# A change to a kernel

A Trainium2 kernel in Tile for eight cores. Each change is traced through the code before it is run; then its result is given, and at the end why.

## The inputs

From the reference program:

~~~python
kernel_name = 'mk_prb_d1_jaxref_r8_c7115a'
_drawn_inputs = setup_float32
def setup_float32(seed: int=0):
    np.random.seed(seed)
    _w = jnp.asarray
    def _L0_attn_setup():
        import jax, jax.numpy as jnp
        import numpy as np
        D_MODEL = 128
        NUM_HEADS = 16
        D_K = D_MODEL // NUM_HEADS
        ROPE_THETA = 10000.0
        def _apply_rope(t):
            S, dk = (t.shape[-2], t.shape[-1])
            inv_freq = 1.0 / ROPE_THETA ** (jnp.arange(0, dk, 2) / dk)
            angles = jnp.outer(jnp.arange(S), inv_freq)
            cos = jnp.repeat(jnp.cos(angles), 2, axis=-1).astype(t.dtype)
            sin = jnp.repeat(jnp.sin(angles), 2, axis=-1).astype(t.dtype)
            t_even = t[..., 0::2]
            t_odd = t[..., 1::2]
            t_rot = jnp.stack([-t_odd, t_even], axis=-1).reshape(t.shape)
            return t * cos + t_rot * sin
        key = jax.random.key(0)
        kx, kq, kk, kv, ko = jax.random.split(key, 5)
        B, S = (4, 256)
        std = (2.0 / (D_MODEL + D_MODEL)) ** 0.5
        def w(k):
            return jax.random.truncated_normal(k, -3.0, 3.0, (D_MODEL, D_MODEL), jnp.float32) * std
        return {'x': jax.random.normal(kx, (B, S, D_MODEL), jnp.float32), 'Wq': w(kq), 'Wk': w(kk), 'Wv': w(kv), 'Wo': w(ko)}
    _L0_attn_in = _L0_attn_setup()
    def _L0_ffn_setup():
        import jax, jax.numpy as jnp
        import numpy as np
        B, T, C, E, K, CAP, H = (8, 256, 128, 8, 2, 512, 512)
        key = jax.random.key(0)
        ks = jax.random.split(key, 6)
        s = 0.02
        return {'x': jax.random.normal(ks[0], (B, T, C), jnp.float32), 'rw1': s * jax.random.normal(ks[1], (C, H), jnp.float32), 'rb1': jnp.zeros((H,), jnp.float32), 'rw2': s * jax.random.normal(ks[2], (H, E), jnp.float32), 'rb2': jnp.zeros((E,), jnp.float32), 'ew1': s * jax.random.normal(ks[3], (E, C, H), jnp.float32), 'eb1': jnp.zeros((E, H), jnp.float32), 'ew2': s * jax.random.normal(ks[4], (E, H, C), jnp.float32), 'eb2': jnp.zeros((E, C), jnp.float32)}
    _L0_ffn_in = _L0_ffn_setup()
    _d = {'L0_attn_x': _L0_attn_in['x'], 'L0_attn_Wq': _L0_attn_in['Wq'], 'L0_attn_Wk': _L0_attn_in['Wk'], 'L0_attn_Wv': _L0_attn_in['Wv'], 'L0_attn_Wo': _L0_attn_in['Wo'], 'L0_ffn_rw1': _L0_ffn_in['rw1'], 'L0_ffn_rb1': _L0_ffn_in['rb1'], 'L0_ffn_rw2': _L0_ffn_in['rw2'], 'L0_ffn_rb2': _L0_ffn_in['rb2'], 'L0_ffn_ew1': _L0_ffn_in['ew1'], 'L0_ffn_eb1': _L0_ffn_in['eb1'], 'L0_ffn_ew2': _L0_ffn_in['ew2'], 'L0_ffn_eb2': _L0_ffn_in['eb2']}
    _x0 = _d['L0_attn_x']
    _d['L0_attn_x'] = jax.random.normal(jax.random.fold_in(jax.random.key(0), 1), (8, 512, 128), dtype=_x0.dtype)
    del _x0
    return _d
def setup_float32(seed=0):
    import zlib
    import numpy as np
    out = dict(_drawn_inputs(seed))
    spreads = {'L0_ffn_rb1': (0.0, 0.1),
     'L0_ffn_rb2': (0.0, 0.1),
     'L0_ffn_eb1': (0.0, 0.719),
     'L0_ffn_eb2': (0.0, 0.1)}
    factors = {}
    for name, (base, spread) in spreads.items():
        noise = np.random.default_rng([zlib.crc32(name.encode()), seed]).standard_normal(out[name].shape)
        drawn = base * np.exp(spread * noise) if base else spread * noise
        out[name] = jnp.asarray(drawn.astype(out[name].dtype))
    for name, factor in factors.items():
        out[name] = (out[name] * factor).astype(out[name].dtype)
    return out
def setup_inputs():
    return {k: jnp.asarray(v).astype(jnp.bfloat16) for k, v in setup_float32(0).items()}
~~~

## The kernel

This version passes the check below.

~~~python
from contextlib import ExitStack
import ml_dtypes
import numpy as np
import concourse.bass as bass
from concourse import mybir
from concourse.libnrt import PhysicalAddress, get_dma_mask_from_physical, logical_to_physical_core_id
F32 = mybir.dt.float32
BF = mybir.dt.bfloat16
AF = mybir.ActivationFunctionType
ALU = mybir.AluOpType
AX = mybir.AxisListType
GROUPS = [list(range(8))]
SCALE = 8 ** -0.5
NORM_LIMIT = 169.0
_A = [(m, 32 * m, 256) for m in range(8)]
_B = [(m, max(256, 32 * m), 512) for m in range(16)]
FILLS = [
    [_A[0], _A[1]],
    [_A[2], _A[3], _A[4]],
    [_A[5], _A[6], _A[7], _B[0]],
    [_B[1], _B[2]],
    [_B[3], _B[4]],
    [_B[5], _B[6]],
    [_B[7], _B[8]],
    [_B[9], _B[10], _B[15]],
    [_B[11], _B[12], _B[13], _B[14]],
]
ORDER = (
    "cV cV cA r2 r3 s g0 cV cA v v r4 cV s cV l cV l l l cA cV s l cV l l cV l cA v s cV l n02 cV l l cA l n03 s "
    "cV cA l l l l cA v s v v v cV s v g1 l l cA l l cA+ cA+ cV cA v v g2 cA+ l cA n12 l cA cV+ l n13 cA+ l cA "
    "cA b1 b2 l l z0 y0 l l y1 w0 z1 w1 "
).split()
def input_shard_spec():
    return {"L0_attn_x": (("core_a", "core_b", "hbm"), None, None)}
def _bf16_consts():
    p = np.arange(128)
    ident = np.eye(128)
    tri = (p[:, None] < p[None, :]).astype(np.float64)
    ones = np.ones((128, 128))
    caus = (np.arange(32)[None, :] >= (p % 32)[:, None]).astype(np.float64)
    bones = (p[:, None] // 32 == np.arange(32)[None, :] // 8).astype(np.float64)
    head = np.concatenate([ident, tri, ones, caus, bones, tri + ident], axis=1)
    inv_freq = 1.0 / 10000.0 ** (np.arange(0, 8, 2) / 8)
    ang = np.outer(np.arange(512), inv_freq)
    cos = np.repeat(np.cos(ang), 2, axis=-1).T
    sin = np.repeat(np.sin(ang), 2, axis=-1).T
    trig = np.concatenate([np.tile(cos, (16, 1)), np.tile(sin, (16, 1))], axis=1)
    big = 1e30
    negm = np.where(p[None, :] <= p[:, None], 0.0, -big)
    negc = np.where(np.arange(32)[None, :] >= (p % 32)[:, None], 0.0, -big)
    negsel = -((p % 32)[:, None] == (p // 32)[None, :]).astype(np.float64)
    blk = (p[:, None] // 8 == np.arange(16)[None, :]).astype(np.float64)
    safe = np.concatenate([negm, negc, negsel, blk], axis=1)
    return [a.astype(ml_dtypes.bfloat16) for a in (head, trig, safe)]
def _f32_consts():
    p = np.arange(128)
    hm = ((p % 32) // 8)[:, None] == np.arange(4)[None, :]
    hsel = p[:, None] == 8 * np.arange(16)[None, :]
    return np.concatenate([hm, np.full((128, 1), 1e-5), hsel], axis=1).astype(np.float32)
def kernel(tc, ins, outs):
    nc = tc.nc
    out = outs[0]
    pid = nc.sync.partition_id()
    headc, trigc, safec = _bf16_consts()
    d_safe = nc.inline_tensor(safec, name="c_safe")
    d_head = nc.inline_tensor(headc, name="c_head")
    d_trig = nc.inline_tensor(trigc, name="c_trig")
    d_f32 = nc.inline_tensor(_f32_consts(), name="c_f32")
    sel = (np.arange(8)[None, :] < np.arange(8)[:, None]).astype(np.float32)
    d_sel = nc.inline_tensor(sel, name="c_sel")
    with (
        tc.sbuf_pool(name="cst", bufs=1) as cp,
        tc.sbuf_pool(name="hgp", bufs=4) as hp,
        tc.sbuf_pool(name="pp", bufs=9) as pp,
        tc.psum_pool(name="psH", bufs=2) as psH,
        tc.psum_pool(name="psO", bufs=1) as psO,
        tc.psum_pool(name="psY", bufs=1) as psY,
        ExitStack() as late,
        tc.manual_schedule(),
    ):
        def sb(shape, dt, name):
            return cp.tile(shape, dt, name=name)
        attn_psum = ExitStack()
        psR = attn_psum.enter_context(tc.psum_pool(name="psR", bufs=4))
        V, A, G, T, SY = nc.vector, nc.scalar, nc.gpsimd, nc.tensor, nc.sync
        wa = sb([128, 1], F32, "wa")
        V.memset(wa[:], 0.0)
        A.activation(out=wa[:], in_=wa[:], func=AF.Sqrt)
        x_sb = sb([128, 4, 128], BF, "x_sb")
        SY.dma_start(out=x_sb[:], in_=ins["L0_attn_x"][:, :, :].rearrange("o (p t) c -> p (o t) c", t=4))
        cf = sb([128, 21], F32, "cf")
        A.dma_start(out=cf[:], in_=d_f32[:, :])
        chead = sb([128, 576], BF, "chead")
        A.dma_start(out=chead[:], in_=d_head[:, :])
        wq = sb([128, 4, 128], BF, "wq")
        wk = sb([128, 4, 128], BF, "wk")
        SY.dma_start(out=wq[:, 0, :], in_=ins["L0_attn_Wq"][:, :])
        SY.dma_start(out=wk[:, 0, :], in_=ins["L0_attn_Wk"][:, :])
        b9 = sb([9, 512], BF, "b9")
        SY.dma_start(out=b9[0:8, :], in_=ins["L0_ffn_eb1"][:, :])
        SY.dma_start(out=b9[8:9, :], in_=ins["L0_ffn_rb1"][:].rearrange("(o h) -> o h", o=1))
        rw1 = sb([128, 512], BF, "rw1")
        SY.dma_start(out=rw1[:], in_=ins["L0_ffn_rw1"][:, :])
        trig = sb([128, 2, 512], BF, "trig")
        A.dma_start(out=trig[:].rearrange("p a b -> p (a b)"), in_=d_trig[:, :])
        wv = sb([128, 128], BF, "wv")
        A.dma_start(out=wv[:], in_=ins["L0_attn_Wv"][:, :])
        rw2 = sb([128, 4, 8], BF, "rw2")
        SY.dma_start(out=rw2[:], in_=ins["L0_ffn_rw2"][:, :].rearrange("(p c) e -> p c e", c=4))
        w1 = sb([128, 8, 512], BF, "w1")
        w2 = sb([128, 8, 4, 128], BF, "w2")
        ew1, ew2 = ins["L0_ffn_ew1"], ins["L0_ffn_ew2"]
        def ld1(a, b):
            SY.dma_start(out=w1[:, a:b, :], in_=ew1[a:b, :, :].rearrange("e c h -> c e h"))
        def ld2(a, b):
            SY.dma_start(out=w2[:, a:b, :, :], in_=ew2[a:b, :, :].rearrange("e (p k) c -> p e k c", k=4))
        ld1(0, 2)
        rb2 = sb([128, 8], BF, "rb2")
        SY.dma_start(out=rb2[:], in_=ins["L0_ffn_rb2"][:].partition_broadcast(128))
        selt = sb([8, 1], F32, "selt")
        SY.dma_start(out=selt[:], in_=d_sel[bass.ds(pid, 1), :].rearrange("o r -> r o"))
        ld2(0, 2)
        ld1(2, 5)
        ld2(2, 5)
        ld1(5, 8)
        ld2(5, 8)
        wo = sb([128, 128], BF, "wo")
        SY.dma_start(out=wo[:], in_=ins["L0_attn_Wo"][:, :])
        eb2 = sb([8, 128], BF, "eb2")
        SY.dma_start(out=eb2[:], in_=ins["L0_ffn_eb2"][:, :])
        csafe = sb([128, 304], BF, "csafe")
        SY.dma_start(out=csafe[:], in_=d_safe[:, :])
        negm, negc, negsel, blk = csafe[:, 0:128], csafe[:, 128:160], csafe[:, 160:288], csafe[:, 288:304]
        ident, tri, ones = chead[:, 0:128], chead[:, 128:256], chead[:, 256:384]
        caus, bones, trieq = chead[:, 384:416], chead[:, 416:448], chead[:, 448:576]
        hmask = [cf[:, h : h + 1] for h in range(4)]
        eps = cf[:, 4:5]
        hsel = cf[:, 5:21]
        yps = psY.tile([128, 4, 128], F32, name="yps")
        ypsf = yps[:].rearrange("p t c -> p (t c)")
        od = psO.tile([128, 2, 256], F32, name="od")
        odf = od[:].rearrange("p a q -> p (a q)")
        wu = sb([128, 512], BF, "wu")
        V.memset(wu[:], 0.0)
        for i in range(9):
            T.matmul(ypsf, lhsT=wu[:, 0:128], rhs=wu[:], start=True, stop=True)
        vbd = sb([128, 16, 4, 32], BF, "vbd")
        V.memset(vbd[:], 0.0)
        for w in (wk, wq):
            G.tensor_scalar(out=w[:, 1, 0::2], in0=w[:, 0, 1::2], scalar1=-1.0, scalar2=None, op0=ALU.mult)
            G.tensor_copy(out=w[:, 1, 1::2], in_=w[:, 0, 0::2])
        self_ = sb([8, 128], F32, "self_")
        call = sb([8, 8], F32, "call")
        flags = sb([1, 8], F32, "flags")
        every = sb([128, 2, 8, 256], BF, "every")
        G.memset(every[:], 0.0)
        open_cc = ExitStack()
        cc = open_cc.enter_context(tc.collective(replica_groups=GROUPS, shared_outs=[call[:]], sems=1))
        st = sb([128, 4, 6], F32, "st")
        mv = sb([128, 4, 2], F32, "mv")
        sd = sb([128, 4], F32, "sd")
        rs = sb([128, 4], F32, "rs")
        xn = sb([128, 4, 128], BF, "xn")
        for t in range(4):
            V.bn_stats(out=st[:, t, :], in_=x_sb[:, t, :])
        for t in range(4):
            V.bn_aggr(out=mv[:, t, :], in_=st[:, t, :])
        A.activation(out=sd[:], in_=mv[:, :, 1], func=AF.Sqrt, bias=eps, scale=1.0)
        A.activation(out=wa[:], in_=wa[:], func=AF.Exp)
        V.reciprocal(out=rs[:], in_=sd[:])
        for t in range(4):
            V.tensor_scalar(out=xn[:, t, :], in0=x_sb[:, t, :], scalar1=mv[:, t, 0:1], scalar2=rs[:, t : t + 1],
                            op0=ALU.subtract, op1=ALU.mult)
        bT = sb([128, 4, 9], F32, "bT")
        for k in range(4):
            T.matmul(odf[:, 9 * k : 9 * k + 9], lhsT=b9[:, k::4], rhs=ident[0:9, 0:9], start=True, stop=True)
        A.copy(out=bT[:].rearrange("p k e -> p (k e)"), in_=odf[:, 0:36])
        xnat = sb([128, 128, 4], BF, "xnat")
        xnatf = xnat[:].rearrange("c p t -> c (p t)")
        for i in range(2):
            xT_ps = psH.tile([128, 2, 128], BF, name="xT_ps", tag="h")
            for t in range(2):
                T.transpose(xT_ps[:, t, :], xn[:, 2 * i + t, :], ident)
            dst = xnat[:, :, 2 * i : 2 * i + 2].rearrange("c p t -> c t p")
            if i == 0:
                A.copy(out=dst, in_=xT_ps[:])
            else:
                V.tensor_copy(out=dst, in_=xT_ps[:])
        rw1v = rw1[:].rearrange("c (p k) -> c p k", k=4)
        rh = sb([128, 4, 512], BF, "rh")
        T.matmul(odf, lhsT=wk[:, 0, :], rhs=xnatf, start=True, stop=True)
        T.matmul(ypsf, lhsT=wk[:, 1, :], rhs=xnatf, start=True, stop=True)
        rr = [psR.tile([128, 512], F32, name="r_ps", tag="r") for _ in range(4)]
        qa = psH.tile([128, 512], F32, name="qa", tag="h")
        qb = psH.tile([128, 512], F32, name="qb", tag="h")
        T.matmul(rr[0][:], lhsT=rw1v[:, :, 0], rhs=xnatf, start=True, stop=True)
        T.matmul(qa[:], lhsT=wq[:, 0, :], rhs=xnatf, start=True, stop=True)
        T.matmul(qb[:], lhsT=wq[:, 1, :], rhs=xnatf, start=True, stop=True)
        for k in range(1, 4):
            T.matmul(rr[k][:], lhsT=rw1v[:, :, k], rhs=xnatf, start=True, stop=True)
        for k in range(4):
            A.activation(out=rh[:, k, :], in_=rr[k][:], func=AF.Relu, bias=bT[:, k, 8:9], scale=1.0)
        for i in range(5):
            T.matmul(rr[0][:], lhsT=wu[:, 0:128], rhs=wu[:], start=True, stop=True)
        attn_psum.close()
        psS = attn_psum.enter_context(tc.psum_pool(name="psS", bufs=1, reuse_waits="tile"))
        qT = sb([128, 512], BF, "qT")
        kT = sb([128, 512], BF, "kT")
        kbd = sb([128, 16, 4, 32], BF, "kbd")
        kTv = kT[:].rearrange("p (m k) -> p m k", k=32)
        def rope(half):
            c = slice(256 * half, 256 * half + 256)
            ts = []
            for a, b in ((odf, ypsf), (qa[:], qb[:])):
                t1 = hp.tile([128, 256], BF, name="t1", tag="rope1")
                t2 = hp.tile([128, 256], BF, name="t2", tag="rope2")
                V.tensor_tensor(out=t1[:], in0=a[:, c], in1=trig[:, 0, c], op=ALU.mult)
                V.tensor_tensor(out=t2[:], in0=b[:, c], in1=trig[:, 1, c], op=ALU.mult)
                ts.append((t1, t2))
            V.tensor_tensor(out=kT[:, c], in0=ts[0][0][:], in1=ts[0][1][:], op=ALU.add)
            V.tensor_tensor(out=qT[:, c], in0=ts[1][0][:], in1=ts[1][1][:], op=ALU.add)
        def block_diag(half):
            ms = slice(8 * half, 8 * half + 8)
            for h in range(4):
                eng = G if half else V
                eng.tensor_scalar(out=kbd[:, ms, h, :], in0=kTv[:, ms, :], scalar1=hmask[h], scalar2=None, op0=ALU.mult)
        v_ps = odf.rearrange("p (m x) -> p m x", m=16)
        wvv = wv[:].rearrange("c (g x d) -> c x g d", g=4, x=4)
        v_sb = sb([128, 16, 4, 8], BF, "v_sb")
        def values():
            for m in range(16):
                for h in range(4):
                    T.matmul(v_ps[32 * h : 32 * h + 32, m, :], lhsT=xnatf[:, 32 * m : 32 * m + 32], rhs=wvv[:, h, :, :],
                             start=True, stop=True)
            A.copy(out=v_sb[:].rearrange("p m g d -> p m (g d)"), in_=v_ps)
        def values_bd(eng, h):
            ps = slice(32 * h, 32 * h + 32)
            eng.tensor_copy(out=vbd[ps, :, :, 8 * h : 8 * h + 8], in_=v_sb[ps, :, :, :])
        def warm(n):
            h_ps = psH.tile([128, 512], F32, name="h_ps", tag="h")
            for _ in range(n):
                T.matmul(h_ps[:], lhsT=wu[:, 0:128], rhs=wu[:], start=True, stop=True)
        G.tensor_copy(out=self_[:], in_=selt[:].to_broadcast([8, 128]))
        rope(0)
        block_diag(0)
        w1v = w1[:].rearrange("c e (p k) -> c e p k", k=4)
        hts = {}
        psT = psL = None
        def chunk(e, k, eng, slot):
            if k == 0:
                hts[e] = hp.tile([128, 4, 512], BF, name="ht", tag="ht")
            pool, tag = (psT, "h2") if slot >= 2 else (psH, "h")
            h_ps = pool.tile([128, 512], F32, name="h_ps", tag=tag)
            T.matmul(h_ps[:], lhsT=w1v[:, e, :, k], rhs=xnatf, start=True, stop=True)
            o = hts[e][:, k, :]
            if eng == "A":
                A.activation(out=o, in_=h_ps[:], func=AF.Relu, bias=bT[:, k, e : e + 1], scale=1.0)
            else:
                V.tensor_scalar(out=o, in0=h_ps[:], scalar1=bT[:, k, e : e + 1], scalar2=0.0, op0=ALU.add, op1=ALU.max)
        acc = sb([128, 4, 128], BF, "acc")
        gk = sb([128, 4, 8], F32, "gk")
        def layer2(e, t):
            for k in range(4):
                T.matmul(yps[:, t, :], lhsT=hts[e][:, k, t::4], rhs=w2[:, e, k, :], start=(k == 0), stop=(k == 3))
        def combine(e):
            gb = gk[:, :, e : e + 1].to_broadcast([128, 4, 128])
            if e == 0:
                V.tensor_tensor(out=acc[:], in0=yps[:], in1=gb, op=ALU.mult)
            else:
                tmp = hp.tile([128, 4, 128], BF, name="tmp", tag="tmp")
                V.tensor_tensor(out=tmp[:], in0=yps[:], in1=gb, op=ALU.mult)
                eng = V if e == 5 else G
                eng.tensor_tensor(out=acc[:], in0=acc[:], in1=tmp[:], op=ALU.add)
        L = sb([128, 4, 8], F32, "L")
        top = sb([128, 4, 8], F32, "top")
        M = sb([128, 4, 8], BF, "M")
        cnt = sb([1, 8], F32, "cnt")
        gl = sb([128, 4, 8], F32, "gl")
        gT = sb([8, 4, 128], BF, "gT")
        dl = sb([128, 4, 8], F32, "dl")
        ex = sb([128, 4, 8], F32, "ex")
        def route0():
            lg_ps = yps[:, 0, 0:32].rearrange("p (t e) -> p t e", t=4)
            for t in range(4):
                for k in range(4):
                    T.matmul(lg_ps[:, t, :], lhsT=rh[:, k, t::4], rhs=rw2[:, k, :], start=(k == 0), stop=(k == 3))
            V.tensor_tensor(out=L[:], in0=lg_ps, in1=rb2[:].unsqueeze(1).to_broadcast([128, 4, 8]), op=ALU.add)
            for t in range(4):
                V.max(out=top[:, t, :], in_=L[:, t, :])
            V.tensor_tensor(out=M[:], in0=L[:], in1=top[:, :, 1:2].to_broadcast([128, 4, 8]), op=ALU.is_ge)
            V.tensor_tensor(out=dl[:], in0=L[:], in1=top[:, :, 0:1].to_broadcast([128, 4, 8]), op=ALU.subtract)
        def route1():
            cnt_ps = yps[0:1, 1, 0:8]
            for t in range(4):
                T.matmul(cnt_ps, lhsT=ones[:, 0:1], rhs=M[:, t, :], start=(t == 0), stop=(t == 3))
            V.tensor_copy(out=cnt[:], in_=cnt_ps)
            nonlocal cc
            (recv,) = cc.sems
            inc = cc.remote_dma_broadcast_einops(call[:], cnt[:], remote_sem=recv, repeat="R p f -> S (R p) f")
            cc.wait_inc(recv, inc, acquire=[call[:]])
            open_cc.close()
            A.activation(out=ex[:], in_=dl[:], func=AF.Exp)
        def route2():
            em = sb([128, 4, 8], F32, "em")
            V.tensor_tensor(out=em[:], in0=ex[:], in1=M[:], op=ALU.mult)
            sm = sb([128, 4], F32, "sm")
            V.tensor_reduce(out=sm[:], in_=em[:], axis=AX.X, op=ALU.add)
            rc = sb([128, 4], F32, "rc")
            V.reciprocal(out=rc[:], in_=sm[:])
            V.tensor_tensor(out=gl[:], in0=em[:], in1=rc[:].unsqueeze(2).to_broadcast([128, 4, 8]), op=ALU.mult)
        def route3():
            pos_ps = yps[:, 2, 0:32].rearrange("p (t e) -> p t e", t=4)
            T.matmul(pos_ps, lhsT=self_[:], rhs=call[:].unsqueeze(1).to_broadcast([8, 4, 8]), start=True, stop=False)
            for u in range(4):
                T.matmul(pos_ps[:, 0 : u + 1, :], lhsT=tri, rhs=M[:, u : u + 1, :].to_broadcast([128, u + 1, 8]),
                         start=False, stop=(u == 3))
                if u < 3:
                    T.matmul(pos_ps[:, u + 1 :, :], lhsT=trieq, rhs=M[:, u : u + 1, :].to_broadcast([128, 3 - u, 8]),
                             start=False, stop=False)
            V.scalar_tensor_tensor(out=gk[:], in0=pos_ps, scalar=512.0, in1=gl[:], op0=ALU.is_lt, op1=ALU.mult)
        def route4():
            gkb = sb([128, 4, 8], BF, "gkb")
            V.tensor_copy(out=gkb[:], in_=gk[:])
            for t in range(4):
                T.matmul(yps[0:8, t, :], lhsT=gkb[:, t, :], rhs=ident, start=True, stop=True)
            A.copy(out=gT[:], in_=yps[0:8, :, :])
        sq = sb([128, 2, 512], BF, "sq")
        flag = sb([1, 1], mybir.dt.int32, "flag")
        def guard0():
            nonlocal cc
            cc = open_cc.enter_context(tc.collective(replica_groups=GROUPS, shared_outs=[flags[:]], sems=1))
            G.tensor_tensor(out=sq[:, 0, :], in0=qT[:], in1=qT[:], op=ALU.mult)
            G.tensor_tensor(out=sq[:, 1, :], in0=kT[:], in1=kT[:], op=ALU.mult)
        def guard1():
            n_ps = psH.tile([128, 8, 16], F32, name="n_ps", tag="h")
            for j in range(8):
                T.matmul(n_ps[:, j, :], lhsT=sq[:, j // 4, 128 * (j % 4) : 128 * (j % 4) + 128], rhs=blk, start=True, stop=True)
            nm = sb([128, 1], F32, "nm")
            V.tensor_reduce(out=nm[:], in_=n_ps[:].rearrange("p j h -> p (j h)"), axis=AX.X, op=ALU.max)
            nb = sb([128, 1], BF, "nb")
            V.tensor_scalar(out=nb[:], in0=nm[:], scalar1=NORM_LIMIT, scalar2=None, op0=ALU.is_gt)
            return nb
        def guard2(nb):
            f_ps = psH.tile([1, 1], F32, name="f_ps", tag="h")
            T.matmul(f_ps[:], lhsT=nb[:], rhs=ones[:, 0:1], start=True, stop=True)
            fm = sb([1, 1], F32, "fm")
            V.tensor_copy(out=fm[:], in_=f_ps[:])
            nonlocal cc
            (recv,) = cc.sems
            inc = cc.remote_dma_broadcast_einops(flags[:], fm[:], remote_sem=recv, repeat="R p f -> S p (R f)")
            cc.wait_inc(recv, inc, acquire=[flags[:]])
            open_cc.close()
            cc = None
        def guard3():
            V.tensor_reduce(out=flag[:], in_=flags[:], axis=AX.X, op=ALU.max)
        Ps = {}
        def scores(i, mxT=None):
            S = psS.tile([128, 4, 512], F32, name="S", tag="S")
            off = 0
            for m, q0, q1 in FILLS[i]:
                n = q1 - q0
                for g in range(4):
                    gs = slice(32 * g, 32 * g + 32)
                    T.matmul(S[:, g, off : off + n], lhsT=kbd[gs, m, :, :].rearrange("p h k -> p (h k)"),
                             rhs=qT[gs, q0:q1], start=True, stop=mxT is None)
                    if mxT is not None:
                        if q0 == 32 * m:
                            T.matmul(S[:, g, off : off + 32], lhsT=ident, rhs=negc, start=False, stop=False)
                        T.matmul(S[:, g, off : off + n], lhsT=negsel[gs, :], rhs=mxT[gs, q0:q1], start=False, stop=True)
                off += n
            P = pp.tile([128, 4, 512], BF, name="P", tag="P")
            Ps[i] = P
            A.activation(out=P[:, :, 0:off], in_=S[:, :, 0:off], func=AF.Exp, scale=SCALE)
            off = 0
            for m, q0, q1 in FILLS[i]:
                if q0 == 32 * m and mxT is None:
                    d = P[:, :, off : off + 32]
                    G.tensor_tensor(out=d, in0=d, in1=caus.unsqueeze(1).to_broadcast([128, 4, 32]), op=ALU.mult)
                off += q1 - q0
        def av(i, half):
            off = 0
            if FILLS[i][0][0] == 0 and half == 0 or i == 2 and half == 1:
                T.matmul(odf, lhsT=wu[:, 0:128], rhs=wu[:], start=True, stop=False)
            for m, q0, q1 in FILLS[i]:
                n = q1 - q0
                if q1 == 256 * (half + 1):
                    last = m == 7 if half == 0 else m == 14
                    c0 = q0 - 256 * half
                    for j in range(2):
                        for g in range(4):
                            lhsT = vbd[:, m, g, :] if j == 0 else bones
                            T.matmul(od[32 * g : 32 * g + 32, j, c0 : c0 + n], lhsT=lhsT, rhs=Ps[i][:, g, off : off + n],
                                     start=False, stop=last and j == 1)
                off += n
        aT = sb([128, 512], BF, "aT")
        rex = [sb([128, 2, 16, 8], BF, f"rex{half}") for half in range(2)]
        def norm1():
            ds = hp.tile([128, 256], F32, name="ds", tag="ds")
            A.copy(out=ds[:], in_=od[:, 1, :])
            return ds
        def norm2(half, ds):
            for u in range(2):
                T.matmul(od[:, 1, 16 * u : 16 * u + 16], lhsT=ds[:, 128 * u : 128 * u + 128], rhs=hsel, start=True, stop=True)
            rd = hp.tile([128, 32], F32, name="rd", tag="rd")
            V.reciprocal(out=rd[:], in_=od[:, 1, 0:32])
            V.tensor_copy(out=rex[half][:].rearrange("p u h d -> p (u h) d"), in_=rd[:].unsqueeze(2).to_broadcast([128, 32, 8]))
        def norm3(half):
            for u in range(2):
                T.matmul(od[:, 1, 128 * u : 128 * u + 128], lhsT=rex[half][:, u, :, :].rearrange("p h d -> p (h d)"), rhs=ident,
                         start=True, stop=True)
            rb = hp.tile([128, 256], BF, name="rb", tag="rb")
            A.copy(out=rb[:], in_=od[:, 1, :])
            V.tensor_tensor(out=aT[:, 256 * half : 256 * half + 256], in0=od[:, 0, :], in1=rb[:], op=ALU.mult)
        bs = sb([128, 4, 128], F32, "bs")
        mine = sb([128, 4, 128], BF, "mine")
        def base_early(base):
            T.matmul(base[:].rearrange("p t c -> p (t c)"), lhsT=ident, rhs=x_sb[:].rearrange("p t c -> p (t c)"), start=True, stop=False)
            for t in range(4):
                T.matmul(base[:, t, :], lhsT=gT[:, t, :], rhs=eb2[:], start=False, stop=False)
        def base_late(base):
            for t in range(4):
                T.matmul(base[:, t, :], lhsT=aT[:, t::4], rhs=wo[:], start=False, stop=(t == 3))
            V.tensor_tensor(out=bs[:], in0=base[:], in1=acc[:], op=ALU.add)
        def layer2_last(yl, a):
            for t in (2 * a, 2 * a + 1):
                for k in range(4):
                    T.matmul(yl[:, t, :], lhsT=hts[7][:, k, t::4], rhs=w2[:, 7, k, :], start=(k == 0), stop=(k == 3))
        def add_expert(y, e, a, dst):
            for t in (2 * a, 2 * a + 1):
                V.scalar_tensor_tensor(out=dst[:, t, :], in0=y[:, t, :], scalar=gk[:, t, e : e + 1], in1=bs[:, t, :],
                                       op0=ALU.mult, op1=ALU.add)
        def send(cc, a):
            recv = cc.sems[a]
            inc = cc.remote_dma_broadcast_einops(every[:, a, :, :], mine[:, 2 * a : 2 * a + 2, :].rearrange("p t c -> p (t c)"),
                                                 remote_sem=recv, repeat="R p f -> S p R f")
            cc.wait_inc(recv, inc, acquire=[every[:, a, :, :]])
        def send_to_first(cc):
            for arm in tc.SwitchCoreId([mybir.EngineType.Pool], n=128):
                rank = arm.logical % 8
                phys = [logical_to_physical_core_id(arm.logical - rank + r, 0, trn_type="TRN2") for r in range(8)]
                to = PhysicalAddress.from_phys(phys[0])
                masks = [get_dma_mask_from_physical(p, phys[0]) for p in phys]
                for a in range(2):
                    cc.remote_dma(every[:, a, rank, :], mine[:, 2 * a : 2 * a + 2, :].rearrange("p t c -> p (t c)"),
                                  remote_sem=cc.sems[a], pid=to.pnc, routing_id=to.rid, dma_engine_mask=masks[rank])
                    if rank == 0:
                        cc.wait_inc(cc.sems[a], sum(m.bit_count() for m in masks), acquire=[every[:, a, :, :]])
        def store():
            for a in range(2):
                SY.dma_start(out=out[:, :, :].rearrange("r (p a t) c -> a p r (t c)", a=2, t=2)[a], in_=every[:, a, :, :])
        avs = [(0, 0), (1, 0), (2, 0), (2, 1), (3, 1), (4, 1), (5, 1), (6, 1), (7, 1), (8, 1)]
        scores(0)
        rope(1)
        values()
        route0()
        warm(4)
        route1()
        for h in range(2):
            values_bd(V, h)
            values_bd(G, 2 + h)
        scores(1)
        nc_, ns, nv, nl = 0, 2, 0, 0
        dsum = {}
        base = yl = nb = None
        for tok in ORDER:
            what = tok[0]
            if what == "c":
                chunk(nc_ // 4, nc_ % 4, tok[1], 2 if tok.endswith("+") else 0)
                nc_ += 1
            elif what == "s":
                scores(ns)
                ns += 1
                if ns == 4:
                    block_diag(1)
                elif ns == 9:
                    attn_psum.close()
                    psT = late.enter_context(tc.psum_pool(name="psT", bufs=2))
                    psL = late.enter_context(tc.psum_pool(name="psL", bufs=2))
            elif what == "v":
                av(*avs[nv])
                if nv in (2, 9):
                    dsum[nv // 9] = norm1()
                nv += 1
            elif what == "l":
                layer2(nl // 4, nl % 4)
                if nl % 4 == 3 and nl < 24:
                    combine(nl // 4)
                nl += 1
            elif what == "n":
                half = int(tok[1])
                if tok[2] == "2":
                    norm2(half, dsum[half])
                else:
                    norm3(half)
            elif what == "r":
                (route2, route3, route4)[int(tok[1]) - 2]()
            elif what == "g":
                if tok == "g0":
                    guard0()
                elif tok == "g1":
                    nb = guard1()
                else:
                    guard2(nb)
            elif tok == "b1":
                base = psL.tile([128, 4, 128], F32, name="base", tag="h")
                base_early(base)
            elif tok == "b2":
                fin_cc = ExitStack()
                fcc = fin_cc.enter_context(tc.collective(replica_groups=GROUPS, shared_outs=[every[:]], sems=2))
                base_late(base)
            elif what == "y":
                if yl is None:
                    yl = psL.tile([128, 4, 128], F32, name="yl", tag="h")
                layer2_last(yl, int(tok[1]))
            elif what == "z":
                add_expert(yps, 6, int(tok[1]), bs)
            else:
                add_expert(yl, 7, int(tok[1]), mine)
        send_to_first(fcc)
        fin_cc.close()
        store()
        guard3()
        late.close()
        over = nc.values_load(flag[0:1, 0:1], min_val=0, max_val=128)
        with tc.If(over > 0), tc.psum_pool(name="psF", bufs=1) as psS:
            mxp = sb([128, 4, 4, 32], BF, "mxp")
            V.memset(mxp[:], 0.0)
            mxT = sb([128, 512], BF, "mxT")
            for u in range(4):
                for g in range(4):
                    gs = slice(32 * g, 32 * g + 32)
                    S = psS.tile([128, 16, 128], F32, name="Sx", tag="S")
                    for m in range(4 * u + 4):
                        T.matmul(S[:, m, :], lhsT=qT[gs, 128 * u : 128 * u + 128], rhs=kbd[gs, m, :, :].rearrange("p h k -> p (h k)"),
                                 start=True, stop=True)
                    dg = hp.tile([128, 4, 4, 32], F32, name="dg", tag="dg")
                    V.tensor_tensor(out=dg[:], in0=S[:, 4 * u : 4 * u + 4, :].rearrange("p m (h k) -> p h m k", h=4),
                                    in1=negm.rearrange("p (m k) -> p m k", m=4).unsqueeze(1).to_broadcast([128, 4, 4, 32]), op=ALU.add)
                    m1 = hp.tile([128, 4], F32, name="m1", tag="m1")
                    V.tensor_reduce(out=m1[:], in_=dg[:].rearrange("p h m k -> p h (m k)"), axis=AX.X, op=ALU.max)
                    if u:
                        m2 = hp.tile([128, 4], F32, name="m2", tag="m2")
                        V.tensor_reduce(out=m2[:], in_=S[:, 0 : 4 * u, :].rearrange("p m (h k) -> p h m k", h=4), axis=AX.XY, op=ALU.max)
                        V.tensor_tensor(out=m1[:], in0=m1[:], in1=m2[:], op=ALU.max)
                    V.tensor_copy(out=mxp[:, u, g, 0:4], in_=m1[:])
                mt_ps = psH.tile([128, 128], BF, name="mt_ps", tag="h")
                T.transpose(mt_ps[:], mxp[:, u, :, :].rearrange("p g k -> p (g k)"), ident)
                V.tensor_copy(out=mxT[:, 128 * u : 128 * u + 128], in_=mt_ps[:])
            for i in range(9):
                scores(i, mxT)
                for j, half in avs:
                    if j == i:
                        av(i, half)
                        if (i, half) == (2, 0) or i == 8:
                            norm2(half, norm1())
                            norm3(half)
            base = od[:].rearrange("p a (b c) -> p (a b) c", c=128)
            base_early(base)
            base_late(base)
            yl = psH.tile([128, 4, 128], F32, name="yl", tag="h")
            with tc.collective(replica_groups=GROUPS, shared_outs=[every[:]], sems=2) as cc:
                for a in range(2):
                    layer2_last(yl, a)
                    add_expert(yps, 6, a, bs)
                    add_expert(yl, 7, a, mine)
                    send(cc, a)
            store()
~~~

## The check

Each version is built for the chip and then run in the instruction-level simulator with its race detector on. The run must end, and the outputs must be finite and agree with the reference within bounds. A version can fail by a data race, a semaphore race, a deadlock, NaN or inf, wrong values, a read of memory that it has not written, or a refusal by the build. The simulator fills memory that was never written with NaN and refuses most reads of bytes that still belong to an earlier tile. Tile gives a tile its slot at its first write; tiles of one tag take their slots in the order in which the code first writes them, while other ready work may be reordered; a deadlock over slots is found when the kernel is built.

## Change 1, to the kernel above

~~~diff
--- before.py
+++ after.py
@@ -85,7 +85,9 @@
         V, A, G, T, SY = nc.vector, nc.scalar, nc.gpsimd, nc.tensor, nc.sync
         wa = sb([128, 1], F32, "wa")
         V.memset(wa[:], 0.0)
-        A.activation(out=wa[:], in_=wa[:], func=AF.Sqrt)
+        wm = sb([128, 1], F32, "wm")
+        V.memset(wm[:], -0.5)
+        A.activation(out=wa[:], in_=wa[:], func=AF.Exp)
         x_sb = sb([128, 4, 128], BF, "x_sb")
         SY.dma_start(out=x_sb[:], in_=ins["L0_attn_x"][:, :, :].rearrange("o (p t) c -> p (o t) c", t=4))
         cf = sb([128, 21], F32, "cf")
@@ -146,14 +148,10 @@
             T.matmul(ypsf, lhsT=wu[:, 0:128], rhs=wu[:], start=True, stop=True)
         vbd = sb([128, 16, 4, 32], BF, "vbd")
         V.memset(vbd[:], 0.0)
-        for w in (wk, wq):
-            G.tensor_scalar(out=w[:, 1, 0::2], in0=w[:, 0, 1::2], scalar1=-1.0, scalar2=None, op0=ALU.mult)
-            G.tensor_copy(out=w[:, 1, 1::2], in_=w[:, 0, 0::2])
         self_ = sb([8, 128], F32, "self_")
         call = sb([8, 8], F32, "call")
         flags = sb([1, 8], F32, "flags")
         every = sb([128, 2, 8, 256], BF, "every")
-        G.memset(every[:], 0.0)
         open_cc = ExitStack()
         cc = open_cc.enter_context(tc.collective(replica_groups=GROUPS, shared_outs=[call[:]], sems=1))
         st = sb([128, 4, 6], F32, "st")
@@ -165,12 +163,19 @@
             V.bn_stats(out=st[:, t, :], in_=x_sb[:, t, :])
         for t in range(4):
             V.bn_aggr(out=mv[:, t, :], in_=st[:, t, :])
-        A.activation(out=sd[:], in_=mv[:, :, 1], func=AF.Sqrt, bias=eps, scale=1.0)
-        A.activation(out=wa[:], in_=wa[:], func=AF.Exp)
-        V.reciprocal(out=rs[:], in_=sd[:])
+        G.tensor_scalar(out=rs[:], in0=mv[:, :, 1], scalar1=1e-5, scalar2=None, op0=ALU.add)
+        G.tensor_tensor(out=rs[:], in0=rs[:], in1=wm[:].to_broadcast([128, 4]), op=ALU.pow)
+        V.scalar_tensor_tensor(out=sd[:], in0=mv[:, :, 0], scalar=-1.0, in1=rs[:], op0=ALU.mult, op1=ALU.mult)
         for t in range(4):
-            V.tensor_scalar(out=xn[:, t, :], in0=x_sb[:, t, :], scalar1=mv[:, t, 0:1], scalar2=rs[:, t : t + 1],
-                            op0=ALU.subtract, op1=ALU.mult)
+            if t % 2 == 0:
+                V.tensor_scalar(out=xn[:, t, :], in0=x_sb[:, t, :], scalar1=mv[:, t, 0:1], scalar2=rs[:, t : t + 1],
+                                op0=ALU.subtract, op1=ALU.mult)
+            else:
+                A.activation(out=xn[:, t, :], in_=x_sb[:, t, :], func=AF.Identity, bias=sd[:, t : t + 1], scale=rs[:, t : t + 1])
+        for w in (wk, wq):
+            G.tensor_scalar(out=w[:, 1, 0::2], in0=w[:, 0, 1::2], scalar1=-1.0, scalar2=None, op0=ALU.mult)
+            G.tensor_copy(out=w[:, 1, 1::2], in_=w[:, 0, 0::2])
+        G.memset(every[:], 0.0)
         bT = sb([128, 4, 9], F32, "bT")
         for k in range(4):
             T.matmul(odf[:, 9 * k : 9 * k + 9], lhsT=b9[:, k::4], rhs=ident[0:9, 0:9], start=True, stop=True)
~~~

### Trace

1. The diff, in order.
 - Hunk 1: the first `A.activation` on `wa` changes from Sqrt to Exp; a new tile `wm` [128,1] F32 is set to -0.5 by `V.memset`.
 - Hunk 2: the G loop that fills `wk[:,1,:]` and `wq[:,1,:]`, and `G.memset(every[:], 0.0)`, leave their place before `open_cc`.
 - Hunk 3: the Sqrt into `sd`, the Exp warm-up and `V.reciprocal` go. `G.tensor_scalar` add, `G.tensor_tensor` pow and `V.scalar_tensor_tensor` take their place, writing `rs`, `rs` and `sd`. `xn` for t = 1, 3 goes to ScalarE with Identity. The G loop and the memset of `every` come back after that. No pool tag or PSUM tile is touched.

2. `wa` and `wm`. `V.memset(wa[:], 0.0)` writes `wa` before `A.activation(out=wa[:], in_=wa[:], func=AF.Exp)` reads it; exp(0) = 1, and no later line reads `wa`. `wm` is a fresh name in `cst`; the pool has bufs=1 and each tile its own name, so it shares no slot. It is written over all 128 partitions and its single column. Growth is a few bytes per partition, at most one padded unit of 32 bytes. The space sum is not near enough to form from this growth.

3. `G.tensor_scalar(out=rs[:], in0=mv[:, :, 1], scalar1=1e-5, ...)`. Shapes: `mv` is [128,4,2], so `mv[:, :, 1]` is [128,4] with step 2 elements (8 bytes), and `rs` is [128,4]. Both are F32 in SBUF, so GpSimd may touch them. The writers of `mv[:, t, 1]` are the four `V.bn_aggr`, t = 0..3, all on V. Tile places the cross-engine wait on the fourth. Variance is nonnegative, so the sum is at least 1e-5.

4. `G.tensor_tensor(out=rs[:], in0=rs[:], in1=wm[:].to_broadcast([128, 4]), op=ALU.pow)`. Is the broadcast shape legal? `wm[:]` is [128,1] and becomes [128,4] with step 0, the form that `selt[:].to_broadcast([8, 128])` already takes on G. Is pow legal on GpSimd as a two-tensor op? The Trainium skill does not say which ALU ops GpSimd has for tensor_tensor; it says that Q7 cores run C++ kernels per opcode, with elementwise fp32 arithmetic. No printed line shows a refusal. The exponent as a tensor rather than an immediate looks chosen to fit a form that is supported. This stays an unknown of the builder.
 Value: for variance 1 the base is 1.00001 and the power -0.5 gives 0.999995, the same as 1/sqrt(var + eps). In1 is the exponent and in0 the base by the order out = in0 op in1, as `ALU.subtract` in `dl` shows with L minus top. In-place: each element is read before its own write, at identical addresses, with no overlap shift.

5. Pool to Pool through SBUF: the pow reads `rs`, which the previous Pool instruction wrote. The Trainium skill's GPSIMD page warns that a Pool instruction that reads partitions a different core wrote may see stale bytes. Here partition p is read by the core that wrote partition p, since both operands start at partition 0. Tile also records the read-after-write on `rs` and generates the semaphore for it; `tc.manual_schedule()` concerns ordering, and the base kernel relies on the same tracking with V after V chains such as `bn_stats` to `bn_aggr`. The order is held.

6. `V.scalar_tensor_tensor(out=sd[:], in0=mv[:, :, 0], scalar=-1.0, in1=rs[:], op0=ALU.mult, op1=ALU.mult)`: (mean × -1) × rs = -mean·rstd. Shapes all [128,4], all starting at partition 0, so the two SBUF inputs share a start quadrant and the hang rule of the Vector engine page is not met. V waits for G on `rs`. G waits on V only for `bn_aggr` and `wm`, both earlier on V's queue: no circle.

7. `xn`. For t = 0, 2: (x - mean)·rs on V, as before. For t = 1, 3: Identity(rs·x + sd) = rs·x - mean·rs. Same value. Operands: `bias=sd[:, t:t+1]` and `scale=rs[:, t:t+1]` are [128,1] F32 pointer operands, which ACTIVATE takes; x_sb is BF16 input, xn BF16 output. The affine is done in fp32, so rounding differs only at fp32 level. Column ranges of `xn` for V and A are disjoint [.., t, ..], in SBUF. Identity sits in the shipped sets as filler, so the Exp set holds it; the load is placed by the compiler anyway. `eps` = `cf[:,4:5]` is now unread; an unread view harms nothing, and `cf` is still read through `hmask` and `hsel`.

8. Are the readers of moved data still after the writers? `wk[:, 1, :]` is read by `T.matmul(ypsf, lhsT=wk[:, 1, :], ...)`, and `wq[:, 1, :]` by the `qb` matmul; both stand below the new place of the loop. `w[:, 0, :]` comes from DMA, with the wait generated. Even columns 0,2,..126 and odd 1,3,..127 cover all 128.

9. `G.memset(every[:], 0.0)` now follows `cc = open_cc.enter_context(tc.collective(... shared_outs=[call[:]], sems=1))`. Could the entry protocol order peers against `every`? That first collective shares `call`; remote writes into `every` come only under `fin_cc` with `shared_outs=[every[:]]`, entered at token b2. The memset precedes this in program order, and the collective that shares `every` is the access that makes its readiness follow the local write. Between lie `guard0`'s `flags` collective and the routing. So a peer's write cannot arrive before the memset is recorded as done.

10. Does G stall inside the first collective? G's new work waits for V's `bn_aggr`, which waits on the `x_sb` DMA. If the collective's entry put a Pool wait for peers before the pow, each core signals readiness at entry, before its local G work, and nothing in that readiness needs the pow. The remote send of `cnt` comes in `route1`, after T, which needs `xn`, which needs G: a straight line with no return edge. No deadlock.

11. Removed waits: `V.reciprocal` waited on A's Sqrt; the new chain V → G → V/A replaces it, with `sd` and `rs` each having one last writer. Later `A.copy` of `bT` and the transposes read `xn` from both engines by tracked dependence.

12. Weighing. Values, shapes, quadrants and orders all close. The riskiest new access is the Pool pow on `rs` beside an unknown of builder support; the line `G.tensor_tensor(out=rs[:], in0=rs[:], in1=wm[:].to_broadcast([128, 4]), op=ALU.pow)` reads only bytes written by the line above and by `V.memset(wm[:], -0.5)`. The forecast is a pass, with a build refusal of pow on Pool the leading alternative.

Verdict before the run: it passes the check (chance of passing: 80 in 100).

### Result

The version passed the check.

## Why change 1 passed

A near version read memory that it had not written, or went out of bounds:

~~~text
concourse.bass_interp.WorkerFailure: Worker process crashed during simulation: 2 (exit code 1), 3 (exit code 1), 4 (exit code 1), 5 (exit code 1), 7 (exit code 1), 8 (exit code 1)
Worker 2 raised RuntimeError: Attempt to read data for sbuf tensor every_181 (id: 30) accessed memory that's uninitialized
(The other workers' errors are in this exception's `raised`, and on stderr.)
~~~

From that version to this one:

~~~diff
--- before.py
+++ after.py
@@ -176,4 +176,5 @@
             G.tensor_scalar(out=w[:, 1, 0::2], in0=w[:, 0, 1::2], scalar1=-1.0, scalar2=None, op0=ALU.mult)
             G.tensor_copy(out=w[:, 1, 1::2], in_=w[:, 0, 0::2])
+        G.memset(every[:], 0.0)
         bT = sb([128, 4, 9], F32, "bT")
         for k in range(4):
~~~

The easiest place to break was `every`, whose `G.memset(every[:], 0.0)` the change takes out above `open_cc` and puts back after the `wk`/`wq` loop.

`send_to_first` directs every core's `cc.remote_dma(every[:, a, rank, :], ...)` at `phys[0]`. Only rank 0 therefore receives: 2 halves times 8 ranks fill its whole tile. Yet every core runs `store()`, which reads `every[:, a, :, :]` for a = 0 and 1. On ranks 1 to 7, outside the guarded fallback, the memset is the only writer before that read.

The near version lacks just that line, and its message names `every_181` as uninitialized, on worker 2 first. How worker numbers map to ranks is not printed; likely the failing ones are non-first ranks. The deciding rule is the check's: no read of unwritten memory.

The late place still serves. The memset precedes `store()` and the collective with `shared_outs=[every[:]]`, and peers' data for `every` is sent only under that collective or, in the fallback, under a later one that also shares `every`. The new arithmetic holds too: pow with -0.5 on variance + 1e-5 gives the reciprocal root, and `sd` = -mean·`rs` is the Identity bias. The run accepted pow on Pool.

On a chip. No chip run of this version is shown, and a pass in the simulator leaves that open.

The trace in hindsight. The forecast was right. Steps 3 to 8 correctly carry the normalisation through, and step 9 comes closest to the near version's fault. It asks only whether a peer's write could meet the late memset; it never asks who reads `every` on ranks 1 to 7, where `store()` finds nothing but the memset's bytes. Two statements are false, though neither touches the verdict. Step 9 says that remote writes into `every` come only under `fin_cc`, but the fallback under `tc.If` opens its own collective with `shared_outs=[every[:]]` and calls `send(cc, a)` there, also after the memset. Step 11 says that the `A.copy` of `bT` reads `xn`; it reads `odf[:, 0:36]`, which the matmuls from `b9` write, and only the transposes read `xn`. Step 9's "makes its readiness follow the local write" and step 10's "If the collective's entry put a Pool wait" rest on assumed builder behaviour. The pass settles, for the build and simulator, step 4's doubt over pow on GpSimd and step 10's over a deadlock.

To carry over. When a change moves a memset of a buffer that remote sends fill, check which cores receive those sends and which read the buffer: a core that stores without receiving depends on the memset alone.
